# A change to a kernel

A Trainium2 kernel in Tile. Each change is traced through the code before it is run; then its result is given, and at the end why.

## The inputs

The reference program's inputs, by name, type and shape:

~~~text
x: float32 [8, 256, 256]
ctx_1024: float32 [8, 77, 256]
mask_BxSxS2_bk1: bool [8, 256, 77]
L0_attn_w_attn: float32 [256, 768]
L0_attn_b_attn: float32 [768]
L0_attn_w_proj: float32 [256, 256]
L0_attn_b_proj: float32 [256]
L0_xattn_Wq: float32 [256, 1024]
L0_xattn_Wk: float32 [256, 1024]
L0_xattn_Wv: float32 [256, 1024]
L0_xattn_Wo: float32 [1024, 256]
L0_ffn_Wg: float32 [256, 8]
L0_ffn_W1: float32 [8, 256, 1024]
L0_ffn_b1: float32 [8, 1024]
L0_ffn_W2: float32 [8, 1024, 256]
L0_ffn_b2: float32 [8, 256]
L1_attn_W_attn: float32 [768, 256]
L1_attn_b_attn: float32 [768]
L1_attn_W_proj: float32 [256, 256]
L1_attn_b_proj: float32 [256]
L1_xattn_Wq: float32 [16, 256, 64]
L1_xattn_Wk: float32 [16, 256, 64]
L1_xattn_Wv: float32 [16, 256, 64]
L1_xattn_bq: float32 [16, 64]
L1_xattn_bk: float32 [16, 64]
L1_xattn_bv: float32 [16, 64]
L1_xattn_Wo: float32 [1024, 256]
L1_xattn_bo: float32 [256]
L1_ffn_router_w: float32 [8, 256]
L1_ffn_rg: float32 [8, 256, 1024]
L1_ffn_ru: float32 [8, 256, 1024]
L1_ffn_rd: float32 [8, 1024, 256]
L1_ffn_sg: float32 [256, 2048]
L1_ffn_su: float32 [256, 2048]
L1_ffn_sd: float32 [2048, 256]
L2_attn_W_qkv: float32 [768, 256]
L2_attn_proj: float32 [16, 16, 128]
L2_attn_W_out: float32 [256, 256]
L2_attn_b_out: float32 [256]
L2_xattn_q_w: float32 [256, 256]
L2_xattn_q_b: float32 [256]
L2_xattn_kv_w: float32 [512, 256]
L2_xattn_kv_b: float32 [512]
L2_xattn_qn_w: float32 [16]
L2_xattn_qn_b: float32 [16]
L2_xattn_kn_w: float32 [16]
L2_xattn_kn_b: float32 [16]
L2_xattn_out_w: float32 [256, 256]
L2_xattn_out_b: float32 [256]
L2_ffn_router_w: float32 [256, 14]
L2_ffn_rms_w: float32 [14, 256]
L2_ffn_w1: float32 [14, 256, 512]
L2_ffn_w2: float32 [14, 512, 256]
L2_ffn_rms_w_s: float32 [2, 256]
L2_ffn_w1_s: float32 [2, 256, 512]
L2_ffn_w2_s: float32 [2, 512, 256]
L3_attn_rms_w: float32 [256]
L3_attn_in_proj_w: float32 [1288, 256]
L3_attn_conv_w: float32 [768, 4]
L3_attn_conv_b: float32 [768]
L3_attn_dt_bias: float32 [8]
L3_attn_A_log: float32 [8]
L3_attn_Dp: float32 [8]
L3_attn_norm_w: float32 [512]
L3_attn_out_proj_w: float32 [256, 512]
L3_xattn_Wq: float32 [256, 256]
L3_xattn_bq: float32 [256]
L3_xattn_Wk: float32 [256, 256]
L3_xattn_bk: float32 [256]
L3_xattn_Wv: float32 [256, 256]
L3_xattn_bv: float32 [256]
L3_xattn_Wp: float32 [256, 256]
L3_xattn_bp: float32 [256]
L3_ffn_W_exp: float32 [256, 1024]
L3_ffn_b_exp: float32 [1024]
L3_ffn_up_weights: float32 [10, 512, 2, 2]
L3_ffn_up_bias: float32 [1024]
L3_ffn_down_weights: float32 [10, 512, 2, 2]
L3_ffn_W_con: float32 [1024, 256]
L3_ffn_b_con: float32 [256]
L3_ffn_down_bias: float32 [256]
~~~

## The kernel

This version passes the check below. Parts that the changes do not touch are left out, as marked.

~~~python
import math
from contextlib import ExitStack
import concourse.bass as bass
import concourse.tile as tile
from concourse import mybir
from concourse.masks import make_identity
F32 = mybir.dt.float32
BF = mybir.dt.bfloat16
I32 = mybir.dt.int32
U32 = mybir.dt.uint32
U8 = mybir.dt.uint8
AF = mybir.ActivationFunctionType
ALU = mybir.AluOpType
AX = mybir.AxisListType
PSUM = bass.MemoryType.PSUM
DRAM = bass.MemoryType.DRAM
P = 128
NB = 8
S = 256
D = 256
NT = 16
NBLK = 4
H = 16
SC = 77
NC = NB * SC
# ... lines 26 to 47 left out
class Build:
# ... lines 49 to 55 left out
        self.wp = pool("wp", 5)
        self.sm = pool("sm", 4)
# ... lines 58 to 60 left out
        self.X = [None] * NT
# ... lines 62 to 65 left out
    def t(self, pool, shape, tag, dt=F32, bufs=None):
        self.n += 1
        return pool.tile(list(shape), dt, tag=tag, name=f"{tag}_{self.n}", **({} if bufs is None else {"bufs": bufs}))
    def ps(self):
        return self.t(self.psp, [P, 512], "ps")
    def psb(self):
        return self.t(self.psp, [P, 1024], "ps", BF)
    def copy(self, out, in_):
        self.flip ^= 1
        if self.flip:
            self.nc.vector.tensor_copy(out, in_)
        else:
            self.nc.scalar.copy(out, in_)
# ... lines 79 to 84 left out
    def mm(self, out, pairs):
        last = len(pairs) - 1
        for i, (lhsT, rhs) in enumerate(pairs):
            self.nc.tensor.matmul(out, lhsT, rhs, start=(i == 0), stop=(i == last))
    def fm(self, name):
        at, w = FM[name]
# ... lines 91 to 97 left out
    def row(self, name):
        r, at, w = ROWS[name]
        return self.rows(r)[:, at : at + w]
# ... lines 101 to 111 left out
        self.ident = self.t(c, [P, P], "ident")
# ... lines 113 to 115 left out
        self.onesb = self.t(c, [P, P], "onesb", BF)
# ... lines 117 to 146 left out
        ps = self.ps()
# ... lines 148 to 164 left out
        self.X[i] = t
# ... lines 166 to 174 left out
    def xt(self, k, i):
        return self.XT[i // 4][:, k, (i % 4) * P : (i % 4 + 1) * P]
    def xtb(self, k, b):
        return self.XT[b // 2][:, k, (b % 2) * S : (b % 2 + 1) * S]
    def transpose_to(self, out, src, n):
        rows = src.shape[0]
        ps = self.ps()
        for k in range(n):
            self.nc.tensor.transpose(ps[:, k * rows : (k + 1) * rows], src[:, k * P : (k + 1) * P], self.ident[:rows, :rows])
        self.copy(out, ps[:, : n * rows].rearrange("p (k n) -> p k n", k=n))
# ... lines 185 to 203 left out
        self.nc.vector.tensor_reduce(out, in_, AX.X, ALU.max, apply_absolute_value=True)
# ... lines 205 to 208 left out
        self.nc.scalar.activation(out, t, AF.Identity, bias=nc_)
# ... lines 210 to 221 left out
    def quant_w(self, pool, w1, w, wT, n):
        nc = self.nc
        W = self.load_w(w, 2, n * P)
# ... lines 225 to 229 left out
        for at in range(0, n, 4):
# ... lines 231 to 244 left out
        for at in range(0, n, 4):
# ... lines 246 to 258 left out
        ps = self.ps()
# ... lines 260 to 278 left out
    def l0_attn(self):
        nc, a = self.nc, self.a
        h16 = lambda t: t.rearrange("p (h d) -> p h d", d=16)
        with ExitStack() as ctx:
            w1 = ctx.enter_context(self.tc.tile_pool(name="l0a1", bufs=1))
            with self.tc.tile_pool(name="l0aw", bufs=2) as ww:
                W = self.quant_w(ww, w1, a["L0_attn_w_attn"], a["L0_attn_w_attnT"], 6)
                Wp = self.quant_w(ww, w1, a["L0_attn_w_proj"], a["L0_attn_w_projT"], 2)
            w2 = ctx.enter_context(self.tc.tile_pool(name="l0a2", bufs=2))
            w3 = ctx.enter_context(self.tc.tile_pool(name="l0a3", bufs=3))
# ... lines 289 to 311 left out
            def qkv(b):
# ... lines 313 to 385 left out
                kp = pads[0]
# ... lines 387 to 405 left out
            def weights(qd, kd, gp):
                e = [self.t(w2, [P, 8, P * (t + 1)], f"e{t}") for t in range(2)]
                for t in range(2):
                    n = P * (t + 1)
                    z = self.t(w2, [P, 8], "z")
                    for j in range(4):
# ... lines 412 to 414 left out
                        for gi in range(2):
                            hh = 4 * gi + j
# ... lines 417 to 422 left out
            def weigh(e, vd, gp, b):
# ... lines 424 to 457 left out
                po = self.ps()[:, :D].rearrange("p (t h d) -> p t h d", t=2, h=8)
# ... lines 459 to 503 left out
    def cross64(self, pre, bias, mask, row):
        nc, a = self.nc, self.a
        with ExitStack() as ctx:
            w1 = ctx.enter_context(self.tc.tile_pool(name=pre + "1", bufs=1))
            w2 = ctx.enter_context(self.tc.tile_pool(name=pre + "2", bufs=2))
            w3 = ctx.enter_context(self.tc.tile_pool(name=pre + "3", bufs=3))
# ... lines 510 to 512 left out
            Wo = self.load_w(a[pre + "_Wo"], 8, 256)
            kT = self.t(w1, [P, 8, NC], "kT")
# ... lines 515 to 541 left out
            def values(b):
                V = self.t(w2, [SC, 1024], "V")
# ... lines 544 to 554 left out
            def weights(b, qT):
                Pt = []
                for t in range(2):
# ... lines 558 to 561 left out
                    for hf in range(2):
                        two = [self.ps()[:, : 4 * SC].rearrange("p (h s) -> p h s", h=4) for par in range(2)]
# ... lines 564 to 573 left out
                        for par in range(2):
                            psv = two[par]
                            po = pr[:, 8 * hf + par : 8 * hf + 8 : 2, :]
# ... lines 577 to 605 left out
            def outputs(Pt, V, between):
                oT = self.t(w2, [P, 8, S], "oT")
                ahead = [turned(Pt, 0), turned(Pt, 1)]
                for n in range(8):
                    next(between, None)
                    po = self.ps()
# ... lines 612 to 627 left out
            V = values(0)
            for b in range(NB):
                between = queries(b + 1) if b + 1 < NB else iter(())
                oT = outputs(Pt, V, between)
                for _ in between:
                    pass
                if b + 1 < NB:
                    Pt = weights(b + 1, self.q_next)
                    V = values(b + 1)
# ... lines 637 to 676 left out
        ps = self.ps()
# ... lines 678 to 691 left out
        before = self.t(pool, [P, NT + 1, E], "before", BF)
# ... lines 693 to 697 left out
        ps = self.ps()[:, : (NT + 1) * E].rearrange("p (i e) -> p i e", e=E)
# ... lines 699 to 739 left out
        rows = self.t(pool, [P, n_tiles], "rrows", I32)
        nc.vector.tensor_scalar(rows, te, part, None, ALU.add)
        nc.vector.tensor_scalar(first, first, float(SL), None, ALU.mult)
        at = self.t(pool, [P, NT, E], "rat")
# ... lines 744 to 761 left out
        for at in range(0, n, 4 * P):
# ... lines 763 to 797 left out
        more = get(self.t(pool, [P, nb], "more", bufs=4), "_v")
# ... lines 799 to 807 left out
        W1, W2, more = expert
# ... lines 809 to 812 left out
        ps = self.ps()
# ... lines 814 to 834 left out
        ps = self.ps()
# ... lines 836 to 852 left out
    def l0_ffn(self):
        nc, a = self.nc, self.a
        with ExitStack() as ctx:
            w1 = ctx.enter_context(self.tc.tile_pool(name="l0f1", bufs=1))
            w2 = ctx.enter_context(self.tc.tile_pool(name="l0f2", bufs=2))
# ... lines 858 to 864 left out
            nc.scalar.activation(s, s, AF.Exp)
            nc.vector.tensor_scalar(s, s, 1.0, None, ALU.add)
            nc.vector.reciprocal(s, s)
# ... lines 868 to 870 left out
            for i in range(NT):
                ps = self.ps()
                nc.tensor.transpose(ps[:8, :P], comb[:, i, :], self.ident)
                cT = self.t(w2, [8, P], "combT")
                self.copy(cT, ps[:8, :P])
                po = self.ps()
                nc.tensor.matmul(po[:, :D], cT, b2, start=True, stop=True)
                nc.vector.tensor_tensor(acc[i], po[:, :D], self.X[i], ALU.add)
            slots, rows = self.route(w1, hot, 8, 256, N0)
            fetch = lambda j: self.fetch(w2, j, "L0_ffn", rows, 8, 8) if j < N0 else None
            ahead = [fetch(0), fetch(1)]
            for i in range(NT):
                self.scatter(xg, slots, i, self.X[i])
            for j in range(N0):
                self.routed_tile(w2, j, ahead[j % 2], 8, xg, eo, AF.Gelu_apprx_tanh, False, True)
                ahead[j % 2] = fetch(j + 2)
            for i in range(NT):
                self.collect(w2, eo, slots, lambda k, i: v[:, i, k : k + 1], acc, i)
    def expert(self, pool, XT, W1, W2, nf, func, src, acc, comb, e, bias, last, W3=None, between=None):
        nc = self.nc
        for blk in range(NBLK):
            if between is not None:
                between()
            hT = self.t(pool, [P, nf, 512], "hT")
            for f in range(nf):
                ps = self.ps()
                self.mm(ps, [(W1[:, k, f * P : (f + 1) * P], XT[blk][:, k, :]) for k in range(2)])
                nc.scalar.activation(hT[:, f, :], ps, func, **({"bias": bias(f)} if bias else {}))
                if W3 is not None:
# ... lines 900 to 902 left out
            for t in range(4):
# ... lines 904 to 906 left out
                if comb is None:
# ... lines 908 to 914 left out
    def combine(self, pool, hot, vals, E):
        out = []
        for k in range(2):
            o = self.t(pool, [P, NT, E], f"comb{k}")
            self.nc.vector.tensor_tensor(o, hot[k], vals[:, :, k : k + 1].to_broadcast([P, NT, E]), ALU.mult)
            out.append(o)
        self.nc.vector.tensor_tensor(out[0], out[0], out[1], ALU.add)
        return out[0]
    def scores(self, qT, kT, b, t, gp, j):
        nc = self.nc
        n = P * (t + 1)
        ps = self.ps().rearrange("p (g s) -> p g s", g=2)
        r = slice(32 * j, 32 * j + 16)
        for gi in range(2):
            g = 2 * gp + gi
            nc.tensor.matmul(
                ps[:, gi, :n], qT[r, g, b * S + t * P : b * S + (t + 1) * P], kT[r, g, b * S : b * S + n], start=True, stop=False
# ... lines 932 to 934 left out
    def l1_attn(self):
        nc, a = self.nc, self.a
        with ExitStack() as ctx:
            w1 = ctx.enter_context(self.tc.tile_pool(name="l1a1", bufs=1))
            w2 = ctx.enter_context(self.tc.tile_pool(name="l1a2", bufs=2))
# ... lines 940 to 943 left out
            mxps, vps = [], []
            for n in range(2):
                mxps.append([self.t(w1, [P, 4, 4, 32], f"mxp{n}{t}") for t in range(2)])
                for m in mxps[n]:
                    nc.gpsimd.memset(m, 0.0)
                v = self.t(w1, [P, 2, H, 32], f"vp{n}")
                nc.gpsimd.memset(v, 0.0)
                nc.gpsimd.memset(v[:, :, :, 16:17], 1.0)
                vps.append(v)
            rows = [slice(32 * j, 32 * j + 32) for j in range(4)]
            many = lambda m, n: m.unsqueeze(1).to_broadcast([P, n, m.shape[1]])
            later = self.t(w1, [P, 2 * P], "later", BF)
            nc.vector.memset(later[:, :P], 0.0)
            nc.vector.tensor_copy(later[:, P:], self.causb)
            unit = self.t(w1, [P, 2 * P], "unit", BF)
# ... lines 959 to 961 left out
            def project_in(b):
                q = self.t(w2, [P, 4, S], "qT")
                k = self.t(w2, [P, 4, S], "kT")
                for o, off in ((k, 512), (q, 0)):
                    for g in range(0, 4, 2):
                        ps = self.ps().rearrange("p (m s) -> p m s", m=2)
                        for m in range(2):
                            c = off + (g + m) * P
                            self.mm(ps[:, m, :], [(Wqk[:, n, c : c + P], self.xtb(n, b)) for n in range(2)])
                        if off:
                            nc.vector.tensor_tensor(
                                o[:, g : g + 2, :], ps, bk[:, g : g + 2].unsqueeze(2).to_broadcast([P, 2, S]), ALU.add
                            )
                        else:
                            for m in range(2):
                                nc.scalar.activation(o[:, g + m, :], ps[:, m, :], AF.Identity, bias=bq[:, g + m : g + m + 1])
                v = vps[b % 2]
                ps = self.ps()
                for t in range(2):
                    self.mm(ps[:, t * D : (t + 1) * D], [(self.xt(n, 2 * b + t), Wv[:, n, :]) for n in range(2)])
                nc.vector.tensor_tensor(
                    v[:, :, :, :16],
                    ps.rearrange("p (t h d) -> p t h d", t=2, h=H),
                    self.row("l1_bv").rearrange("p (h d) -> p h d", h=H).unsqueeze(1).to_broadcast([P, 2, H, 16]),
                    ALU.add,
                )
                return q, k, v
            def shift(b, q, k):
                q2 = self.t(w2, [P, 4, S], "q2")
                for t in range(2):
                    n = P * (t + 1)
                    mxp = mxps[b % 2][t]
                    for gs in ((0, 1, 2, 3),) if t == 0 else ((0, 1), (2, 3)):
                        ps = mats(gs, n)
                        for j in range(4):
                            nc.tensor.matmul(ps[j], self.identb, many(later[:, 2 * P - n :], len(gs)), start=True, stop=False)
                        for i, g in enumerate(gs):
                            for j, r in enumerate(rows):
                                nc.tensor.matmul(
                                    ps[j][:, i, :], q[r, g, t * P : (t + 1) * P], k[r, g, :n], start=False, stop=(g == gs[-1])
                                )
                        for j in range(4):
                            nc.vector.tensor_reduce(
                                mxp[:, gs[0] : gs[-1] + 1, j, 16], ps[j], AX.X, ALU.max, negate=True
                            )
                    pt = self.ps().rearrange("p (g s) -> p g s", g=4)
                    for g in range(4):
                        nc.tensor.transpose(pt[:, g, :], mxp[:, g].rearrange("p j d -> p (j d)"), self.ident)
                    c = slice(t * P, (t + 1) * P)
                    nc.vector.tensor_tensor(q2[:, :, c], pt, q[:, :, c], ALU.add)
                return q2
            def weights(q2, k):
                e = {}
                for c, gs in ((0, (0, 1)), (0, (2, 3)), (1, (0, 1, 2, 3))):
# ... lines 1016 to 1019 left out
                    for i, g in enumerate(gs):
                        for j, r in enumerate(rows):
                            nc.tensor.matmul(
                                ps[j][:, i, :], k[r, g, c * P : (c + 1) * P], q2[r, g, c * P :], start=False, stop=(g == gs[-1])
                            )
                    o = self.t(w2, [P, 4, len(gs), n], "e", bufs=5)
                    for j in range(4):
                        nc.scalar.activation(o[:, j], ps[j], AF.Exp, scale=0.25)
                    for i, g in enumerate(gs):
                        e[c, g] = o[:, :, i, :]
                return e
            def weigh(b, e, v):
                o = self.t(w2, [P, 4, S], "oT")
                for gp in range(2):
                    ps = self.ps().rearrange("p (g s) -> p g s", g=2)
                    for i in range(2):
                        g = 2 * gp + i
                        for c in range(2):
                            for j, r in enumerate(rows):
                                nc.tensor.matmul(
                                    ps[r, i, c * P :], v[:, c, 4 * g + j, :], e[c, g][:, j, :], start=(c == 0), stop=(c == 1)
                                )
                    self.copy(o[:, 2 * gp : 2 * gp + 2, :], ps)
                self.heads_out(b, o, Wp, "l1_bo", w2)
            q, k, v = project_in(0)
            q2 = shift(0, q, k)
            for b in range(NB):
                e = weights(q2, k)
                prev = (b, e, v)
                if b + 1 < NB:
# ... lines 1050 to 1056 stand in the diff
            for g in range(4):
# ... lines 1058 to 1064 stand in the diff
    def project(self, i, o, W, row, pool):
        oT = self.t(pool, [P, 2, P], "oT2")
        self.transpose_to(oT, o, 2)
        res = self.add_row(i, self.row(row))
        ps = self.ps()
        self.mm(ps[:, :D], [(oT[:, k, :], W[:, k, :]) for k in range(2)])
        self.finish(i, ps[:, :D], res)
    def l1_ffn(self):
        nc, a = self.nc, self.a
        CAP, SLOTS = 320, 2560
        with ExitStack() as ctx:
            w1 = ctx.enter_context(self.tc.tile_pool(name="l1f1", bufs=1))
            w2 = ctx.enter_context(self.tc.tile_pool(name="l1f2", bufs=2))
# ... lines 1078 to 1083 left out
            nc.vector.tensor_tensor(s, s, r.unsqueeze(2).to_broadcast([P, NT, 8]), ALU.mult)
# ... lines 1085 to 1088 left out
            nc.vector.reciprocal(den, den)
            cum, _ = self.rank(w1, hot, 8)
            wk, dst, src = [], [], []
            for k in range(2):
# ... lines 1093 to 1096 left out
                nc.vector.tensor_reduce(slot, m, AX.X, ALU.add)
# ... lines 1098 to 1109 left out
                wk.append(w), dst.append(di), src.append(si)
            for i in range(NT):
                self.scatter(xg, dst, i, self.X[i])
            acc = self.accs(w1)
            for hf in range(2):
                c = slice(hf * 1024, (hf + 1) * 1024)
# ... lines 1116 to 1118 left out
                self.expert(w2, self.XT, Wg, Wd, 8, AF.Silu, acc if hf else self.X, acc, None, 0, None, False, W3=Wu)
            for e in range(8):
# ... lines 1121 to 1131 left out
                for f in range(8):
                    c = slice(f * P, (f + 1) * P)
# ... lines 1134 to 1139 left out
                for at, n in parts:
                    ps = self.ps()
                    self.mm(ps[:n, :D], [(hT[:, f, at : at + n], Wd[:, f, :]) for f in range(8)])
                    y = self.t(w2, [P, D], "y", bufs=3)
                    self.copy(y[:n, :], ps[:n, :D])
                    nc.sync.dma_start(eo[e * CAP + at : e * CAP + at + n, :], y[:n, :])
            for i in range(NT):
                for k in range(2):
                    y = self.t(w2, [P, D], f"gy{k}", bufs=3)
                    nc.gpsimd.indirect_dma_start(
                        out=y[:],
                        out_offset=None,
                        in_=eo[:],
                        in_offset=bass.IndirectOffsetOnAxis(ap=src[k][:, i : i + 1], axis=0),
# ... lines 1154 to 1230 stand in the diff
        bc = lambda t: t[:rows].unsqueeze(2).to_broadcast([rows, n, 16])
        bw = lambda t: t[:rows].unsqueeze(1).to_broadcast([rows, n, 16])
        m = self.t(self.sm, [P, 32], "hm")[:, :n]
        nc.vector.tensor_reduce(m[:rows], q, AX.X, ALU.add)
        nc.vector.tensor_scalar(m[:rows], m[:rows], 1.0 / 16, None, ALU.mult)
        nc.vector.tensor_tensor(q, q, bc(m), ALU.subtract)
        sq = self.t(pool, [P, 512], "sq")[:rows, : n * 16].rearrange("p (n d) -> p n d", d=16)
        nc.scalar.activation(sq, q, AF.Square)
        v = self.t(self.sm, [P, 32], "hv")[:, :n]
        nc.vector.tensor_reduce(v[:rows], sq, AX.X, ALU.add)
        self.rsqrt(v[:rows], v[:rows], 1.0 / 16, 1e-6)
        nc.vector.tensor_tensor(q, q, bc(v), ALU.mult)
        nc.gpsimd.tensor_tensor(q, q, bw(wb[:, 0:16]), ALU.mult)
        nc.gpsimd.tensor_tensor(q, q, bw(wb[:, 16:32]), ALU.add)
    def l2_xattn(self):
        nc, a = self.nc, self.a
        with ExitStack() as ctx:
            w1 = ctx.enter_context(self.tc.tile_pool(name="l2x1", bufs=1))
            w2 = ctx.enter_context(self.tc.tile_pool(name="l2x2", bufs=2))
            W = self.load_w(a["L2_xattn_W"], 2, 1024)
# ... lines 1251 to 1257 stand in the diff
                nc.gpsimd.memset(z, 0.0)
            for z in kpad + vps:
                nc.gpsimd.memset(z[:, :, 16:17], 1.0)
            rows = [slice(32 * j, 32 * j + 32) for j in range(4)]
            kT = self.t(w1, [P, 4, NC], "kT")
            for n, at in enumerate(range(0, NC, P)):
# ... lines 1264 to 1275 stand in the diff
                ps = self.ps()
                self.mm(ps[:SC, :D], [(self.cT[:, k, b * SC : (b + 1) * SC], W[:, k, 512:768]) for k in range(2)])
                nc.vector.tensor_tensor(
                    v[:SC, :, :16],
                    ps[:SC, :D].rearrange("p (h d) -> p h d", h=H),
                    self.row("l2x_kvb")[:SC, D:].rearrange("p (h d) -> p h d", h=H),
                    ALU.add,
                )
                q = self.t(w2, [P, 2, D], "q")
                ps = self.ps()
                for t in range(2):
                    self.mm(ps[:, t * D : (t + 1) * D], [(self.xt(k, 2 * b + t), W[:, k, :256]) for k in range(2)])
                nc.vector.tensor_tensor(
                    q,
                    ps.rearrange("p (t n) -> p t n", t=2),
                    self.row("l2x_qb").unsqueeze(1).to_broadcast([P, 2, D]),
                    ALU.add,
                )
                self.head_norm(w2, q.rearrange("p t (h d) -> p (t h) d", d=16), 32, self.row("l2x_qn"))
                qp = qpad[b % 3]
                qh = q.rearrange("p t (h d u) -> p t h d u", h=H, u=2)
                ev, od = qh[:, :, :, :, 0], qh[:, :, :, :, 1]
                cs = lambda n: rope[:, :, n, :].unsqueeze(2).to_broadcast([P, 2, H, 8])
                for c, (x, y, op) in enumerate(((0, 1, ALU.subtract), (1, 0, ALU.add))):
                    u1 = self.t(w2, [P, 2, H, 8], "u1")
                    u2 = self.t(w2, [P, 2, H, 8], "u2")
                    eng = nc.vector if c else nc.gpsimd
                    eng.tensor_tensor(u1, ev, cs(x), ALU.mult)
# ... lines 1304 to 1317 stand in the diff
                            nc.tensor.matmul(
# ... lines 1319 to 1328 stand in the diff
                e = []
                for gp in range(2):
                    ps = [self.ps()[:SC].rearrange("p (g s) -> p g s", g=2) for j in range(4)]
                    for i in range(2):
                        for j, r in enumerate(rows):
                            g = 2 * gp + i
                            nc.tensor.matmul(
                                ps[j][:, i, :], kT[r, g, b * SC : (b + 1) * SC], q2[r, g, :], start=True, stop=True
                            )
                    o = self.t(w2, [SC, 4, 2, S], "e", bufs=3)
                    for j in range(4):
                        nc.scalar.activation(o[:, j], ps[j], AF.Exp, scale=0.25)
                    e.append(o)
                return e
            def weigh(b, e, v):
                o = self.t(w2, [P, 4, S], "oT")
                for gp in range(2):
                    ps = self.ps().rearrange("p (g s) -> p g s", g=2)
                    for i in range(2):
                        for j, r in enumerate(rows):
                            h = 4 * (2 * gp + i) + j
                            nc.tensor.matmul(ps[r, i, :], v[:SC, h, :], e[gp][:, j, i, :], start=True, stop=True)
                    self.copy(o[:, 2 * gp : 2 * gp + 2, :], ps)
                self.heads_out(b, o, W[:, :, 768:1024], "l2x_ob", w2)
            ahead = [queries(0), queries(1)]
            q2 = shift(0, ahead[0][0])
            for b in range(NB):
                e, v = weights(b, q2), ahead[0][1]
                ahead.pop(0)
# ... lines 1358 to 1365 stand in the diff
        out = []
        for i in range(NT):
            if i % 4 == 0:
                out.append(self.t(pool, [P, 2, 512], f"xr{i // 4}"))
            x = self.t(self.tmp, [P, D], "xb")
            self.nc.gpsimd.tensor_scalar(x, self.X[i], r[:, i : i + 1], 1.0, ALU.mult, ALU.mult)
            if each is not None:
                each(i, x)
            self.transpose_to(out[-1][:, :, (i % 4) * P : (i % 4 + 1) * P], x, 2)
        return out
    def l2_ffn(self):
        nc, a = self.nc, self.a
        self.l3_hold()
        with ExitStack() as ctx:
            w1 = ctx.enter_context(self.tc.tile_pool(name="l2f1", bufs=1))
# ... lines 1381 to 1389 left out
            nc.vector.reciprocal(den, den)
            nc.vector.tensor_tensor(v[:, :, 0:2], v[:, :, 0:2], den.to_broadcast([P, NT, 2]), ALU.mult)
# ... lines 1392 to 1394 left out
            with ExitStack() as inner:
                w3 = inner.enter_context(self.tc.tile_pool(name="l2fs", bufs=1))
                w4 = inner.enter_context(self.tc.tile_pool(name="l2fh", bufs=2))
                xr = self.normed_xT(w3, 1.1920929e-07, lambda i, x: self.scatter(xg, slots, i, x))
                for n in range(2):
                    t = self.t(self.wp, [P, 2048], "w")
# ... lines 1401 to 1407 left out
                    self.expert(
                        w4, xr, W1, W2, 4, AF.Silu, acc if n else self.X, acc, None, 0, None, False,
                        between=lambda: next(prep, None),
                    )
            w2 = ctx.enter_context(self.tc.tile_pool(name="l2f2", bufs=2))
            fetch = lambda j: self.fetch(w2, j, "L2_ffn", rows, 4, 2) if j < N2 else None
            ahead = [fetch(0), fetch(1)]
            for j in range(N2):
                next(prep, None)
                self.routed_tile(w2, j, ahead[j % 2], 4, xg, eo, AF.Silu, True, False)
                ahead[j % 2] = fetch(j + 2)
# ... lines 1419 to 1422 left out
    def l3_attn(self):
        nc, a = self.nc, self.a
        with ExitStack() as ctx:
            w1 = ctx.enter_context(self.tc.tile_pool(name="l3a1", bufs=1))
            w2 = ctx.enter_context(self.tc.tile_pool(name="l3a2", bufs=2))
            w3 = ctx.enter_context(self.tc.tile_pool(name="l3a3", bufs=3))
# ... lines 1429 to 1431 left out
            Wo = self.load_w(a["L3_attn_Wo"], 4, 256)
            Wt = self.t(w1, [P, 2, 8], "Wt")
            nc.sync.dma_start(Wt, Wi[:, 1280:].rearrange("(k p) n -> p k n", p=P))
            for w, name, n in ((Wz, "l3_rw", 2), (Wx, "l3_rw", 2), (Wt, "l3_rw", 2), (Wo, "l3_nw", 4)):
# ... lines 1436 to 1445 left out
            maskb = self.t(w1, [P, 3, P], "maskb", BF)
# ... lines 1447 to 1449 left out
            bt = lambda t: t.unsqueeze(1).to_broadcast([P, NT, 8])
# ... lines 1451 to 1455 left out
            nc.vector.tensor_tensor(z, ps, bt(self.row("l3_dtb")), ALU.add)
            nc.scalar.activation(u, z, AF.Abs)
            nc.scalar.activation(u, u, AF.Exp, scale=-1.0)
            nc.vector.tensor_scalar(s2, u, 2.0, None, ALU.add)
            nc.vector.reciprocal(s2, s2)
# ... lines 1461 to 1469 left out
            nc.scalar.activation(na, self.row("l3_al"), AF.Exp)
# ... lines 1471 to 1482 left out
            for b in range(NB):
                xp = self.t(w2, [P, 6, S + 3], "xpad")
                nc.gpsimd.memset(xp[:, :, 0:3], 0.0)
                for c in range(0, 6, 2):
# ... lines 1487 to 1495 left out
                    self.copy(xp[:, c : c + 2, 3:], ps.rearrange("p (m s) -> p m s", m=2))
# ... lines 1497 to 1508 left out
                for t in range(2):
# ... lines 1510 to 1513 left out
                    zs.append(o)
                xd = self.t(w2, [P, 2, 8, 64], "xd")
                xs = self.t(w1, [P, 2, 8, 64], "xs")
                for t in range(2):
                    ps = self.ps()
                    for c in range(4):
                        nc.tensor.transpose(ps[:, c * P : (c + 1) * P], cv[:, c, t * P : (t + 1) * P], self.ident)
                    pv = ps.rearrange("p (h d) -> p h d", h=8)
                    bc = lambda v: v.unsqueeze(2).to_broadcast([P, 8, 64])
                    nc.vector.tensor_tensor(xd[:, t], pv, bc(dt[:, 2 * b + t, :]), ALU.mult)
                    nc.vector.tensor_tensor(xs[:, t], pv, bc(self.row("l3_dp")), ALU.mult)
# ... lines 1525 to 1528 left out
                self.copy(G, ps[:, :384])
                py = [self.ps() for t in range(2)]
                for h in range(8):
                    ps = self.ps()
                    col = lambda t: ad[:, 2 * b + t, h : h + 1].to_broadcast([P, P])
# ... lines 1534 to 1536 left out
                    E = self.t(w3, [P, 384], "E")
                    for t, c in ((0, slice(0, S)), (1, slice(S, 384))):
                        nc.scalar.activation(E[:, c], ps[:, c], AF.Exp, bias=ncs[:, 2 * b + t, h : h + 1])
                    nc.vector.tensor_tensor(E, E, G, ALU.mult)
                    hs = slice(h * 64, (h + 1) * 64)
                    self.mm(py[0][:, hs], [(E[:, :P], xd[:, 0, h, :])])
                    self.mm(py[1][:, hs], [(E[:, P:S], xd[:, 0, h, :]), (E[:, S:], xd[:, 1, h, :])])
                for t in range(2):
# ... lines 1545 to 1549 left out
                    r2 = self.t(self.sm, [P, 1], "r2")
# ... lines 1551 to 1555 left out
                    nc.gpsimd.tensor_tensor(x2, self.X[i], self.X[i], ALU.add)
                    ps = self.ps()
                    self.mm(ps[:, :D], [(yT[:, k, :], Wo[:, k, :]) for k in range(4)])
# ... lines 1559 to 1563 left out
        rows = q.shape[0]
# ... lines 1565 to 1573 left out
    def l3_xattn(self):
        nc, a = self.nc, self.a
        with ExitStack() as ctx:
            w1 = ctx.enter_context(self.tc.tile_pool(name="l3x1", bufs=1))
            w2 = ctx.enter_context(self.tc.tile_pool(name="l3x2", bufs=2))
            W = self.load_w(a["L3_xattn_W"], 2, 1024)
# ... lines 1580 to 1585 left out
            for b in range(NB):
                kv = self.t(w2, [P, 513], "kv")
# ... lines 1588 to 1604 left out
                nc.vector.tensor_tensor(
                    q,
                    ps.rearrange("p (t n) -> p t n", t=2),
                    self.row("l3x_bq").unsqueeze(1).to_broadcast([P, 2, D]),
# ... lines 1609 to 1611 left out
                for t in range(2):
# ... lines 1613 to 1617 left out
                    z = self.t(self.sm, [P, 2, 8], "z")
                    nc.vector.reciprocal(z, ps[:, :, P:])
                    o = self.t(w2, [P, D], "o")
                    for g in range(2):
                        nc.vector.tensor_tensor(
                            o[:, g * P : (g + 1) * P].rearrange("p (h d) -> p h d", h=8),
                            ps[:, g, :P].rearrange("p (h d) -> p h d", h=8),
                            z[:, g, :].unsqueeze(2).to_broadcast([P, 8, 16]),
# ... lines 1626 to 1628 left out
                    self.project(2 * b + t, o, W[:, :, 768:1024], "l3x_bp", w2)
    def l3_hold(self):
        if self.l3w is not None:
# ... lines 1632 to 1637 left out
    def l3_prep(self, pool):
# ... lines 1639 to 1668 left out
        ps = self.ps()
        for f in range(8):
            nc.tensor.transpose(ps[:, f : f + 1], ub[0:1, f * P : (f + 1) * P], self.ident[0:1, 0:1])
        nc.vector.tensor_tensor(bu, ps[:, :8], self.fm("l3f_ub"), ALU.add)
        for f in range(0, 8, 2):
            ps = self.ps()
            for m in range(2):
                for k in range(2):
                    nc.tensor.transpose(
                        ps[:, m * D + k * P : m * D + (k + 1) * P], dn[:, k, (f + m) * P : (f + m + 1) * P], self.ident
                    )
            self.copy(wd[:, f : f + 2, :], ps.rearrange("p (m n) -> p m n", m=2))
    def l3_ffn(self):
        nc = self.nc
        new = self.l3_hold()
        with ExitStack() as ctx:
            w1 = ctx.enter_context(self.tc.tile_pool(name="l3f1", bufs=1))
            w2 = ctx.enter_context(self.tc.tile_pool(name="l3f2", bufs=2))
# ... lines 1687 to 1690 left out
            bias = self.t(w1, [P, D], "bias")
            nc.vector.tensor_tensor(bias, self.row("l3f_bc"), self.row("l3f_bd"), ALU.add)
            acc = self.accs(w1)
            for i in range(NT):
                nc.gpsimd.tensor_tensor(acc[i], self.X[i], bias, ALU.add)
            self.expert(w2, self.XT, up, wd, 8, AF.Gelu, acc, acc, None, 0, lambda f: bu[:, f : f + 1], True)
    def store(self, out):
        o = out.rearrange("b (t p) d -> (b t) p d", p=P)
        for i in range(NT):
            self.nc.sync.dma_start(o[i], self.X[i])
LAYERS = ("l0_attn", "l0_xattn", "l0_ffn", "l1_attn", "l1_xattn", "l1_ffn", "l2_attn", "l2_xattn", "l2_ffn", "l3_attn", "l3_xattn", "l3_ffn")
def build(tc, a, out, layers=LAYERS):
    with ExitStack() as ctx:
        g = Build(tc, a, ctx)
        g.setup()
        g.load_x()
        for l in layers:
            if l == "l0_xattn":
                g.cross64("L0_xattn", False, None, None)
            elif l == "l1_xattn":
                g.cross64("L1_xattn", True, a["mask"], g.row("l1x_bo"))
# ... lines 1712 to 1714 left out
def layout(inp):
    import numpy as np
    g = {k: np.asarray(v) for k, v in inp.items()}
    T = lambda w: np.ascontiguousarray(w.T)
    cols = lambda v: np.ascontiguousarray(v.reshape(-1, P).T)
    def pad16(w):
        o = np.zeros(w.shape[:-1] + (16, 32), w.dtype)
        o[..., :16] = w.reshape(w.shape[:-1] + (16, 16))
        return o.reshape(w.shape[:-1] + (512,))
    fm = np.zeros((P, NFM), np.float32)
    def put(name, v):
        at, w = FM[name]
        assert v.shape == (P, w), (name, v.shape)
# ... lines 1728 to 1736 left out
    for n in "qkv":
        put(f"l1x_b{n}", cols(g[f"L1_xattn_b{n}"].reshape(-1)))
    put("l2f_rw", cols(g["L2_ffn_rms_w_s"].reshape(-1)))
    put("l3_rw", cols(g["L3_attn_rms_w"]))
    put("l3_nw", cols(g["L3_attn_norm_w"]))
    put("l3_cw", np.ascontiguousarray(g["L3_attn_conv_w"].reshape(6, P, 4).transpose(1, 0, 2).reshape(P, 24)))
    put("l3_cb", cols(g["L3_attn_conv_b"]))
    put("l3f_ub", cols(g["L3_ffn_up_bias"]))
    rows = np.zeros((NROW, ROWW), np.float32)
    def putr(name, v):
        r, at, w = ROWS[name]
# ... lines 1748 to 1753 left out
    putr("l2_bo", g["L2_attn_b_out"])
    putr("l2x_qb", g["L2_xattn_q_b"])
    putr("l2x_kvb", g["L2_xattn_kv_b"])
    putr("l2x_ob", g["L2_xattn_out_b"])
    putr("l2x_qn", np.concatenate([g["L2_xattn_qn_w"], g["L2_xattn_qn_b"]]))
    putr("l2x_kn", np.concatenate([g["L2_xattn_kn_w"], g["L2_xattn_kn_b"]]))
# ... lines 1760 to 1765 left out
    putr("l3x_bkv", np.concatenate([g["L3_xattn_bk"], g["L3_xattn_bv"]]))
    putr("l3x_bp", g["L3_xattn_bp"])
    inv = np.float32(1.0) / np.float32(10000.0) ** (np.arange(0, 16, 2, dtype=np.float32) / np.float32(16))
    ang = np.arange(S, dtype=np.float32)[:, None] * inv[None, :]
    rope = np.stack([np.cos(ang), np.sin(ang)], 1).astype(np.float32)
    o = {
        "x": g["x"],
        "ctxT": T(g["ctx_1024"].reshape(NC, D)),
# ... lines 1774 to 1785 left out
    for n in ("q", "k", "v"):
        o[f"L1_xattn_W{n}"] = np.ascontiguousarray(g[f"L1_xattn_W{n}"].transpose(1, 0, 2).reshape(D, 1024))
    def table(*ws):
        part = lambda w: w.reshape(w.shape[0], -1, P, w.shape[-1]).transpose(0, 2, 1, 3).reshape(w.shape[0] * P, -1)
        return np.ascontiguousarray(np.concatenate([part(w) for w in ws], 1))
    o["L0_ffn_W1t"] = table(g["L0_ffn_W1"])
    o["L0_ffn_W2t"] = table(g["L0_ffn_W2"])
    o["L0_ffn_v"] = table(g["L0_ffn_b1"][:, :, None])
    o["L2_ffn_Wt"] = table(g["L2_ffn_w1"], g["L2_ffn_w2"])
    o["L2_ffn_v"] = table(g["L2_ffn_rms_w"][:, :, None])
    o["L0_attn_w_attnT"] = T(g["L0_attn_w_attn"])
    o["L0_attn_w_projT"] = T(g["L0_attn_w_proj"])
    w = T(g["L1_attn_W_attn"])
    o["L1_attn_Wqk"] = np.concatenate([pad16(w[:, :256]), pad16(w[:, 256:512])], 1)
    o["L1_attn_Wv"] = np.ascontiguousarray(w[:, 512:])
# ... lines 1801 to 1810 stand in the diff
    o["L3_attn_Wo"] = T(g["L3_attn_out_proj_w"])
    o["L3_xattn_W"] = np.concatenate([T(g[f"L3_xattn_W{n}"]) for n in "qkvp"], 1)
    o["L3_ffn_WcT"] = T(g["L3_ffn_W_con"])
    o["L3_ffn_b_exp"] = g["L3_ffn_b_exp"].reshape(1, 1024)
    o["L3_ffn_up"] = np.ascontiguousarray(g["L3_ffn_up_weights"].transpose(0, 2, 3, 1).reshape(10, 4 * 512))
    o["L3_ffn_dn"] = np.ascontiguousarray(g["L3_ffn_down_weights"].transpose(0, 2, 3, 1).reshape(10, 4 * 512))
    return o
def kernel(**inputs):
    import concourse.bacc as bacc
    import numpy as np
    from concourse.bass_utils import run_bass_kernel_spmd
    arrays = {f"in_{n}": np.ascontiguousarray(v) for n, v in layout(inputs).items()}
    nc = bacc.Bacc("TRN2", target_bir_lowering=False, num_devices=1)
    a = {
        n[3:]: nc.dram_tensor(n, v.shape, mybir.dt.from_np(v.dtype), kind="ExternalInput").ap()
        for n, v in arrays.items()
    }
    out = nc.dram_tensor("out_dram", (NB, S, D), F32, kind="ExternalOutput").ap()
# ... lines 1829 to 1832 left out
~~~

## The check

Each version is built for the chip and then run in the instruction-level simulator with its race detector on. The run must end, and the outputs must be finite and agree with the reference within bounds. A version can fail by a data race, a semaphore race, a deadlock, NaN or inf, wrong values, a read of memory that it has not written, or a refusal by the build. The simulator fills memory that was never written with NaN and refuses most reads of bytes that still belong to an earlier tile. Tile gives a tile its slot at its first write; tiles of one tag take their slots in the order in which the code first writes them, while other ready work may be reordered; a deadlock over slots is found when the kernel is built. The race detector takes semaphore waits and drains, with what follows from them, as order. Queue order serves between TensorE's matmuls and transposes, except in the row-tile case below; on another engine it does not order a compute instruction's write after an earlier compute instruction's read, whatever the distance. It also counts as data races, when nothing orders them, two engines on one PSUM bank and 32-partition quadrant, reads included; two matmuls from different row tiles of one tiling mode into one bank and quadrant; and two Pool instructions in which different Q7 cores both read or both write the same 16 partitions, the cores being counted from each operand's start partition. A wait on an engine's compute instruction covers its earlier compute instructions. Most reads of SBUF or PSUM bytes last written under another tensor's name are refused, padding included.

## Change 1, to the kernel above

~~~diff
--- before.py
+++ after.py
@@ -1050,7 +1050,7 @@
                     q, k, v = project_in(b + 1)
                     q2 = shift(b + 1, q, k)
                 weigh(*prev)
-    def heads_out(self, b, oT, W, row, pool):
+    def heads_out(self, b, oT, W, row, pool, eps=None):
         nc = self.nc
         for t in range(2):
             ps = self.ps()
@@ -1058,7 +1058,11 @@
                 nc.tensor.transpose(ps[:, g * P : (g + 1) * P], oT[:, g, t * P : (t + 1) * P], self.ident)
             ph = ps.rearrange("p (h d) -> p h d", h=H)
             rz = self.t(self.sm, [P, H], "rz")
-            nc.vector.reciprocal(rz, ph[:, :, 16])
+            if eps is None:
+                nc.vector.reciprocal(rz, ph[:, :, 16])
+            else:
+                nc.vector.tensor_scalar(rz, ph[:, :, 16], eps, None, ALU.add)
+                nc.vector.reciprocal(rz, rz)
             o = self.t(pool, [P, H, 16], "o")
             nc.vector.tensor_tensor(o, ph[:, :, :16], rz.unsqueeze(2).to_broadcast([P, H, 16]), ALU.mult)
             self.project(2 * b + t, o.rearrange("p h d -> p (h d)"), W, row, pool)
@@ -1154,77 +1158,105 @@
                     )
                     nc.vector.scalar_tensor_tensor(acc[i], y, wk[k][:, i : i + 1], acc[i], ALU.mult, ALU.add)
                 self.layernorm(i, acc[i])
-    def elu1(self, pool, out, ps, shape):
-        nc = self.nc
-        m = self.t(pool, shape, "elu")
-        nc.scalar.activation(m, ps, AF.Relu, scale=-1.0)
-        nc.scalar.activation(m, m, AF.Exp, scale=-1.0)
-        nc.vector.scalar_tensor_tensor(out, ps, 0.0, m, ALU.max, ALU.add)
     def l2_attn(self):
         nc, a = self.nc, self.a
         with ExitStack() as ctx:
+            w1 = ctx.enter_context(self.tc.tile_pool(name="l2a1", bufs=1))
             w2 = ctx.enter_context(self.tc.tile_pool(name="l2a2", bufs=2))
-            w3 = ctx.enter_context(self.tc.tile_pool(name="l2a3", bufs=4))
             W = self.load_w(a["L2_attn_W"], 2, 768)
-            pj = self.t(self.wp, [P, 2048], "w").rearrange("p (g h f) -> p g h f", g=2, h=8)
-            nc.sync.dma_start(pj.rearrange("p g h f -> p g (h f)"), a["L2_attn_pj"].rearrange("g p n -> p g n"))
+            pj = self.t(w1, [P, 2, 2, P], "pj")
+            nc.sync.dma_start(pj, a["L2_attn_pj"])
             Wo = self.load_w(a["L2_attn_Wo"], 2, 256)
+            vps = []
+            for n in range(2):
+                v = self.t(w1, [P, 2, H, 32], f"vp{n}")
+                nc.gpsimd.memset(v, 0.0)
+                nc.gpsimd.memset(v[:, :, :, 16:17], 1.0)
+                vps.append(v)
+            neg1 = self.t(w1, [P, 1], "neg1")
+            nc.vector.memset(neg1, -1.0)
+            ones = self.t(w1, [1, 512], "ones", BF)
+            nc.vector.memset(ones, 1.0)
+            rows = [slice(32 * j, 32 * j + 32) for j in range(4)]
+            place = lambda h: (h // 8, (h % 8) // 2, h % 2)
+            def project_in(b):
+                qk = []
+                for n in range(2):
+                    ps = self.ps().rearrange("p (m s) -> p m s", m=2)
+                    for m in range(2):
+                        c = (2 * n + m) * P
+                        self.mm(ps[:, m, :], [(W[:, k, c : c + P], self.xtb(k, b)) for k in range(2)])
+                    o = self.t(w2, [P, 2, S], "qk"[n])
+                    self.copy(o, ps)
+                    qk.append(o)
+                v = vps[b % 2]
+                ps = self.ps()
+                for t in range(2):
+                    self.mm(ps[:, t * D : (t + 1) * D], [(self.xt(k, 2 * b + t), W[:, k, 512:768]) for k in range(2)])
+                self.copy(v[:, :, :, :16], ps.rearrange("p (t h d) -> p t h d", t=2, h=H))
+                return qk[0], qk[1], v
+            def features(two):
+                ps = [self.ps().rearrange("p (i n) -> p i n", i=2) for j in range(4)]
+                for j in range(4):
+                    nc.tensor.matmul(
+                        ps[j].rearrange("p i n -> p (i n)"), self.onesb[0:1, :], ones, start=True, stop=False
+                    )
+                for i in range(2):
+                    for j, r in enumerate(rows):
+                        lhsT, rhs = two(i, r)
+                        nc.tensor.matmul(ps[j][:, i, :], lhsT, rhs, start=False, stop=(i == 1))
+                f = self.t(w2, [P, 4, 2, S], "f", bufs=4)
+                for j in range(4):
+                    nc.scalar.activation(f[:, j], ps[j], AF.Exp, bias=neg1)
+                    nc.vector.scalar_tensor_tensor(f[:, j], ps[j], 1.0, f[:, j], ALU.max, ALU.min)
+                return f
+            def keys(kT):
+                return [
+                    features(lambda g, r: (kT[r, g, t * P : (t + 1) * P], pj[r, g].rearrange("p u f -> p (u f)")))
+                    for t in range(2)
+                ]
+            def sums(kp, v):
+                ps = self.ps().rearrange("p (g f) -> p g f", g=4)
+                for h0 in range(0, H, 4):
+                    for t in range(2):
+                        for n, r in enumerate(rows):
+                            g, j, u = place(h0 + n)
+                            nc.tensor.matmul(
+                                ps[r, h0 // 4, :], v[:, t, h0 + n, :], kp[t][:, j, g, u * P : (u + 1) * P],
+                                start=(t == 0), stop=(t == 1),
+                            )
+                o = self.t(w2, [P, 4, P], "kvT")
+                self.copy(o, ps)
+                return o
+            def turn(kvT):
+                kv = self.t(w2, [P, H, 32], "kv")
+                self.transpose_to(
+                    kv.rearrange("p (g j) d -> p g (j d)", g=4), kvT.rearrange("p g f -> p (g f)"), 4
+                )
+                return kv
+            def weigh(qp, kv):
+                o = self.t(w2, [P, 4, S], "oT")
+                for gp in range(2):
+                    ps = self.ps().rearrange("p (g s) -> p g s", g=2)
+                    for i in range(2):
+                        for n, r in enumerate(rows):
+                            h = 4 * (2 * gp + i) + n
+                            g, j, u = place(h)
+                            nc.tensor.matmul(ps[r, i, :], kv[:, h, :], qp[g][:, j, u, :], start=True, stop=True)
+                    self.copy(o[:, 2 * gp : 2 * gp + 2, :], ps)
+                return o
+            q, k, v = project_in(0)
+            kp = keys(k)
             for b in range(NB):
-                qk = self.t(w2, [P, 4, S], "qk")
-                for n in range(0, 4, 2):
-                    ps = self.ps()
-                    for m in range(2):
-                        self.mm(
-                            ps[:, m * S : (m + 1) * S],
-                            [(W[:, k, (n + m) * P : (n + m + 1) * P], self.xtb(k, b)) for k in range(2)],
-                        )
-                    self.copy(qk[:, n : n + 2, :], ps.rearrange("p (m s) -> p m s", m=2))
-                v = self.t(w2, [P, 2, H, 17], "v")
-                nc.gpsimd.memset(v[:, :, :, 16:17], 1.0)
-                for t in range(2):
-                    ps = self.ps()
-                    self.mm(ps[:, :D], [(self.xt(k, 2 * b + t), W[:, k, 512:768]) for k in range(2)])
-                    self.copy(v[:, t, :, :16], ps[:, :D].rearrange("p (h d) -> p h d", h=H))
-                kv = self.t(w2, [P, H, 17], "kv")
-                for hq in range(4):
-                    g, h0 = hq // 2, 4 * (hq % 2)
-                    kp = []
-                    for t in range(2):
-                        ps = self.ps()
-                        self.mm(
-                            ps,
-                            [(qk[:, 2 + g, t * P : (t + 1) * P], pj[:, g, h0 : h0 + 4, :].rearrange("p h f -> p (h f)"))],
-                        )
-                        o = self.t(w3, [P, 512], "kp")
-                        self.elu1(w3, o, ps, [P, 512])
-                        kp.append(o)
-                    ps = self.ps()[:, : 4 * 17].rearrange("p (h d) -> p h d", h=4)
-                    for hh in range(4):
-                        self.mm(
-                            ps[:, hh, :],
-                            [(kp[t][:, hh * P : (hh + 1) * P], v[:, t, 4 * hq + hh, :]) for t in range(2)],
-                        )
-                    self.copy(kv[:, 4 * hq : 4 * hq + 4, :], ps)
-                po = [self.ps()[:, : H * 17].rearrange("p (h d) -> p h d", h=H) for t in range(2)]
-                for hp in range(8):
-                    g = hp // 4
-                    ps = self.ps()
-                    for m in range(2):
-                        self.mm(ps[:, m * S : (m + 1) * S], [(pj[:, g, (2 * hp + m) % 8, :], qk[:, g, :])])
-                    qp = self.t(w3, [P, 512], "kp")
-                    self.elu1(w3, qp, ps, [P, 512])
-                    for m in range(2):
-                        h = 2 * hp + m
-                        for t in range(2):
-                            c = m * S + t * P
-                            self.mm(po[t][:, h, :], [(qp[:, c : c + P], kv[:, h, :])])
-                for t in range(2):
-                    z = self.t(self.sm, [P, H], "z")
-                    nc.vector.tensor_scalar(z, po[t][:, :, 16], 1e-8, None, ALU.add)
-                    nc.vector.reciprocal(z, z)
-                    o = self.t(w2, [P, H, 16], f"o{t}")
-                    nc.vector.tensor_tensor(o, po[t][:, :, :16], z.unsqueeze(2).to_broadcast([P, H, 16]), ALU.mult)
-                    self.project(2 * b + t, o.rearrange("p h d -> p (h d)"), Wo, "l2_bo", w2)
+                kvT = sums(kp, v)
+                qp = [features(lambda u, r: (pj[r, g, u, :], q[r, g, :])) for g in range(2)]
+                kv = turn(kvT)
+                if b + 1 < NB:
+                    q, k, v = project_in(b + 1)
+                o = weigh(qp, kv)
+                if b + 1 < NB:
+                    kp = keys(k)
+                self.heads_out(b, o, Wo, "l2_bo", w2, 1e-8)
     def head_norm(self, pool, q, n, wb):
         nc = self.nc
         rows = q.shape[0]
@@ -1251,7 +1283,7 @@
             rope = self.t(w1, [P, 2, 2, 8], "rope")
             nc.sync.dma_start(rope, a["rope"].rearrange("(t p) c d -> p t c d", p=P))
             qpad = [self.t(w1, [P, 2, H, 32], f"qpad{n}") for n in range(3)]
-            kpad = [self.t(w1, [P, H, 32], f"kpad{n}") for n in range(2)]
+            kpad = [self.t(w1, [P, H, 32], f"kpad{n}") for n in range(3)]
             mxps = [self.t(w1, [P, 4, 4, 32], f"mxp{n}") for n in range(2)]
             vps = [self.t(w1, [P, H, 32], f"vp{n}") for n in range(3)]
             for z in qpad + kpad + mxps + vps:
@@ -1264,12 +1296,11 @@
                 m = min(P, NC - at)
                 ps = self.ps()
                 self.mm(ps[:m, :D], [(self.cT[:, k, at : at + m], W[:, k, 256:512]) for k in range(2)])
-                kv = self.t(w2, [P, D], "kk")
-                nc.vector.tensor_tensor(kv[:m], ps[:m, :D], self.row("l2x_kvb")[:m, :D], ALU.add)
-                kh = kv[:m].rearrange("p (h d) -> p h d", h=H)
+                kp = kpad[n % 3]
+                kh = kp[:m, :, :16]
+                hd = lambda v: v.rearrange("p (h d) -> p h d", h=H)
+                nc.vector.tensor_tensor(kh, hd(ps[:m, :D]), hd(self.row("l2x_kvb")[:m, :D]), ALU.add)
                 self.head_norm(w2, kh, H, self.row("l2x_kn"))
-                kp = kpad[n % 2]
-                nc.gpsimd.tensor_copy(kp[:m, :, :16], kh)
                 self.transpose_to(kT[:, :, at : at + m], kp[:m].rearrange("p h d -> p (h d)"), 4)
             def queries(b):
                 v = vps[b % 3]
@@ -1304,14 +1335,13 @@
                     eng.tensor_tensor(u2, od, cs(y), ALU.mult)
                     eng.tensor_tensor(qp[:, :, :, c:16:2], u1, u2, op)
                 return qp, v
-            def shift(b, qp):
+            def shift(b, qp, between=None):
                 qT = self.t(w2, [P, 4, S], "qT")
                 q2 = self.t(w2, [P, 4, S], "q2")
                 for t in range(2):
                     self.transpose_to(qT[:, :, t * P : (t + 1) * P], qp[:, t].rearrange("p h d -> p (h d)"), 4)
-                for t in range(2):
-                    c = slice(t * P, (t + 1) * P)
-                    mxp = mxps[t]
+                tiles = [slice(t * P, (t + 1) * P) for t in range(2)]
+                for t, c in enumerate(tiles):
                     ps = [self.ps()[:, : 4 * SC].rearrange("p (g s) -> p g s", g=4) for j in range(4)]
                     for g in range(4):
                         for j, r in enumerate(rows):
@@ -1319,10 +1349,13 @@
                                 ps[j][:, g, :], qT[r, g, c], kT[r, g, b * SC : (b + 1) * SC], start=True, stop=True
                             )
                     for j in range(4):
-                        nc.vector.tensor_reduce(mxp[:, :, j, 16], ps[j], AX.X, ALU.max, negate=True)
+                        nc.vector.tensor_reduce(mxps[t][:, :, j, 16], ps[j], AX.X, ALU.max, negate=True)
+                if between is not None:
+                    between()
+                for t, c in enumerate(tiles):
                     pt = self.ps().rearrange("p (g s) -> p g s", g=4)
                     for g in range(4):
-                        nc.tensor.transpose(pt[:, g, :], mxp[:, g].rearrange("p j d -> p (j d)"), self.ident)
+                        nc.tensor.transpose(pt[:, g, :], mxps[t][:, g].rearrange("p j d -> p (j d)"), self.ident)
                     nc.vector.tensor_tensor(q2[:, :, c], pt, qT[:, :, c], ALU.add)
                 return q2
             def weights(b, q2):
@@ -1358,8 +1391,9 @@
                 if b + 2 < NB:
                     ahead.append(queries(b + 2))
                 if b + 1 < NB:
-                    q2 = shift(b + 1, ahead[0][0])
-                weigh(b, e, v)
+                    q2 = shift(b + 1, ahead[0][0], lambda: weigh(b, e, v))
+                else:
+                    weigh(b, e, v)
     def normed_xT(self, pool, eps, each=None):
         r = self.t(pool, [P, NT], "rms")
         self.rsqrt(r, self.meansq(pool), 1.0 / D, eps)
@@ -1801,10 +1835,10 @@
     o["L1_attn_Wp"] = T(g["L1_attn_W_proj"])
     o["L1_ffn_rw"] = T(g["L1_ffn_router_w"])
     o["L2_attn_W"] = T(g["L2_attn_W_qkv"])
-    pj = np.zeros((2, 8, 16, 8, 128), np.float32)
+    pj = np.zeros((4, 2, 16, 2, 2, 128), np.float32)
     for h in range(H):
-        pj[h // 8, h % 8, :, h % 8, :] = g["L2_attn_proj"][h]
-    o["L2_attn_pj"] = pj.reshape(2, P, 8 * 128)
+        pj[h % 8 // 2, h % 2, :, h // 8, h % 2, :] = g["L2_attn_proj"][h]
+    o["L2_attn_pj"] = pj.reshape(P, 2, 2, 128)
     o["L2_attn_Wo"] = T(g["L2_attn_W_out"])
     o["L2_xattn_W"] = np.concatenate([T(g["L2_xattn_q_w"]), T(g["L2_xattn_kv_w"]), T(g["L2_xattn_out_w"])], 1)
     o["L3_attn_Wi"] = T(g["L3_attn_in_proj_w"])
~~~

### Trace

1. Hunks in order.
- `heads_out`: new `eps` argument; `tensor_scalar` from PSUM `ph[:, :, 16]` into `rz`, then `reciprocal` in place.
- `l2_attn` rewritten: `elu1` and pool `l2a3` removed; new `w1` tiles `pj` [P,2,2,128], `vp0`, `vp1`, `neg1`, `ones` [1,512] bf16; `w2` tags `q`, `k`, `f` (bufs 4), `kvT`, `kv`, `oT`; row-tiled and column-tiled matmuls into tag `ps`.
- `l2_xattn`: `kpad` grows to 3.
- Key loop: add and `head_norm` work in place on `kp[:m, :, :16]`; the Pool copy goes.
- `shift`: split in two loops with `between()` in the middle.
- Main loop: `weigh` runs inside `shift`.
- `layout`: `pj` becomes (4,2,16,2,2,128), reshaped to [128,2,2,128].

2. `heads_out` with `eps`. One PSUM tensor input, an immediate, an fp32 SBUF output: legal on VectorE. `reciprocal(rz, rz)` follows on the same engine and reads what the previous line wrote, a dependency Tile tracks on the tile `rz`. The removed code formed the same `z + 1e-8`, inverted.

3. Layout of `pj`. Partition = 32·(h%8//2) + 16·(h%2) + d, free index [g = h//8, u = h%2, f]. For h=11: j=1, u=1, g=1, partitions 48..63. In `kT[:, g, :]` feature row (h%8)·16+d = 48+d for h=11, which agrees. Rows 32..47 (head 10) at u=1 are zero, so a K=32 contraction over `rows[1]` with `pj[r, 1, 1, :]` picks head 11 alone. `place(11)` = (1,1,1), the same triple.

4. `project_in`. n=0: c=0,128 gives q; n=1: c=256,384 gives k; tags "q" and "k". Each `mm` group closes before the next `start=True` in that bank, so only bits of a finished group are cleared. The v copy fills columns 0..15 of `vps[b % 2]`; column 16 is 1 and 17..31 are 0 from the memsets, so all 32 columns are written before `sums`. `project_in(b+2)` rewrites the buffer after `sums` of trip b in program order, a write-after-read that Tile tracks.

5. Arithmetic of `features`. With x the projection, PSUM holds x+1. `Exp` with `bias=neg1` gives e^x; `scalar_tensor_tensor` gives min(max(x+1, 1), e^x). For x=2: min(3, 7.39)=3. For x=-1: min(1, 0.37)=0.37. That equals elu(x)+1. For x above about 88 the Exp overflows to inf before the min; the input scale is not printed, and the old form never exponentiated a positive value. A remote possibility.

6. Accumulation flags in `features`. The seed matmul has `start=True`, lhsT `self.onesb[0:1, :]` [1,128], rhs `ones` [1,512], both bf16 at partition 0. It clears the bank's bits on four quadrants and sets all 512 columns on 128 partitions. The i=0 and i=1 matmuls (`start=False`, M=128, N=256) then add onto 1.0 in columns 0..255 and 256..511. The content of `onesb` is set in lines left out.

7. Does the seed collide with the accumulating matmuls? The seed reads operands at partition 0 with K=1, so its row tile starts at row 0. The matmul into `ps[j]` reads `rows[j]`, K=32, row tile 32j. For j=1,2,3, bank `ps[j]` therefore receives a write from row tile 0 and then from row tile 32, 64 or 96, all four quadrants, both with M=128. The Trainium skill, "TensorE: Matmul & The Clock Gate", states that the row position follows the operands' start partition in strips of 32, and that matmuls in distinct row groups run concurrently. A K=1 operand occupies one 32-row strip, the same shape as K=32 with 128 columns, so both fall in one tiling mode.

8. Is anything ordering them? Issue order: seeds into banks j=0,1,2,3, then i=0 for j=0..3. Both sides are TensorE instructions; Tile gives two of those queue order only, and the check does not accept queue order across row tiles of one tiling mode in one bank and quadrant. No wait is printed between the seed loop and the `two(i, r)` loop. The Trainium skill, "PSUM — Partial Sum Buffer", states that different row tiles may not access one bank at once and that software has to synchronise them. The seeds in `l1_attn` differ: `self.identb` contracts over 128 partitions, the full-array mode. First occurrence: `kp = keys(k)` before trip 0, t=0, seed into `ps[1]` against the matmul on `kT[32:64, 0, 0:128]`. How the builder rounds K=1 to a tile size is not printed; on the printed operands this is an unordered pair in one bank and quadrant.

9. ScalarE and VectorE both read `ps[j]`. The VectorE op also reads `f[:, j]`, written by the activation, so a wait separates them for each j, and different j are different banks.

10. Slots of `f`, bufs 4. Order of first writes: kp(0) two tiles, qp(0) two tiles, kp(1) two tiles. kp(1) takes the slots of kp(0), released after `sums` of trip 0. qp(1) needs those of qp(0), released after `weigh` of trip 0, which needs `kv` and no further slot of `f`. Trips 4 and 7 repeat this; trip 7 asks for no further keys. No cycle. Space: `f` is 4·2·256·4 = 8 KiB × 4 = 32 KiB; `q`,`k` 8 KiB, `kvT`,`kv` 8 KiB, `oT` 8 KiB, `w1` about 11 KiB; the resident total cannot be formed.

11. `sums`. Output `ps[r, h0//4, :]`, M=32, quadrant n, K=128. Per quadrant: t=0 start, t=1 accumulate, then the next h0 starts; one open group per quadrant at a time. For h0=8, n=3: h=11, `kp[t][:, 1, 1, 128:256]`, head 11. All 512 columns on 128 partitions are written before the copy. `turn` yields `kv[f, 4g+j, d]`, matching h = h0+n.

12. `weigh`. `qp[g][:, j, u, :]` is [f, S] for head 8g+2j+u; the lambda is called within its own comprehension step, so `g` and `t` bind correctly. `kv[:, h, :]` is [128,32], K=128, column tiles only. Row 16 is the normaliser, rows 17..31 are zero, and `heads_out` reads head 4g+n at `ph[:, h]`.

13. `l2_xattn` keys. NC=616, n=0..4, m=128,128,128,128,104, buffers 0,1,2,0,1. All three `kpad` tiles are covered by the memset loops. The add overwrites `[:m, :, :16]` before `head_norm`; column 16 stays 1. The last transpose reads `kp[:104]` only.

14. `shift` split. `mxps[0]` and `mxps[1]` are separate tiles, both reduced before either transpose. The eight score banks are released by the reduces, so `weigh` holds no PSUM against them. `weigh(b)` touches `e`, `v`, `oT`; the lambda runs within trip b. `qT` (bufs 2) lives across `weigh` with one slot spare.

15. Weighing. Indices, flags, slots and first writes close. The overflow of step 5 depends on data and is unlikely. The pair of steps 7 and 8 is present on every schedule and is met at the first `keys` call of `l2_attn`; it rests on K=1 sharing the 32-row mode. The forecast is a PSUM bank conflict reported as a data race.

Verdict before the run: it fails with a data race (chance of passing: 27 in 100).

### Result

The version failed with a data race.

~~~text
PsumBankConflict: PSUM bank conflict (core 0): PE WRITE(ps_5472_19982) and the earlier PE WRITE(ps_5472_19982) both use PSUM bank 7, partitions 0-31, and nothing orders them: the earlier instruction is PE instruction #10120 and engine PE is only synchronized with PE instructions through #10112. PSUM collision: two Tensor Engine matmuls from different row tiles (stationary operands at SBUF partitions 0 and 32, tiling mode 32x128) write the same PSUM bank quadrant (partitions 0-127 and 0-127) without ordering. The PE array runs different row tiles of one tiling mode concurrently; on trn2 this is NRT error 1004 (PSUM_COLLISION) at 4 or more fp32 columns per matmul and silently wrong sums at 1-2 columns.
Prior Instruction I-19986 :  PE Matmult out=[dt.float32@ps_5472_19982_set:[[512, 128], [1, 512]]] in=[dt.bfloat16@ones_5465_19959_set:[[512, 1], [1, 512]], dt.bfloat16@onesb_3_82_set:[[128, 1], [1, 128]]] start_tensor_calc=True stop_tensor_calc=False tile_size=(32, 128) tile_position=(0, 0) ldweights=False 
Current Instruction I-19990 :  PE Matmult out=[dt.float32@ps_5472_19982_set:[[512, 128], [1, 256]]] in=[dt.float32@pj_5460_19947_set+16384:[[512, 32], [1, 256]], dt.float32@k_5469_19973_set+16384:[[512, 32], [1, 128]]] start_tensor_calc=False stop_tensor_calc=False tile_size=(32, 128) tile_position=(32, 0) 
~~~

## Trying a fix

Steps 7 and 8 found it: the prior write is the K=1 seed of `ones` and `onesb` at position (0, 0), the current one the `pj`/`k` matmul at (32, 0), both in mode 32x128. A repair has to seed outside that mode, as `l1_attn` does with `self.identb`.

~~~diff
--- before.py
+++ after.py
@@ -1176,5 +1176,5 @@
             neg1 = self.t(w1, [P, 1], "neg1")
             nc.vector.memset(neg1, -1.0)
-            ones = self.t(w1, [1, 512], "ones", BF)
+            ones = self.t(w1, [P, 512], "ones", BF)
             nc.vector.memset(ones, 1.0)
             rows = [slice(32 * j, 32 * j + 32) for j in range(4)]
@@ -1200,5 +1200,5 @@
                 for j in range(4):
                     nc.tensor.matmul(
-                        ps[j].rearrange("p i n -> p (i n)"), self.onesb[0:1, :], ones, start=True, stop=False
+                        ps[j].rearrange("p i n -> p (i n)"), self.identb, ones, start=True, stop=False
                     )
                 for i in range(2):
~~~

The seed now contracts over 128 partitions, so no second row tile of mode 32x128 writes the bank; the seeds of `l1_attn` take this form and pass. Identity times ones still puts 1.0 in all 512 columns, and `ones` reserves the same 1 KiB per partition. That `identb` holds the identity rests on a left-out line. The remaining risks are the overflow of step 5 and a fault hidden behind this one. Chance of passing: 86 in 100.

The patched version passed the check.

The run bears out the step's row-tile pair and the patch cures the fault: it adds no wait and gives up no part of the change; it was not run on a chip. The cause's "has to seed outside that mode" is too strong: a seed read at partition 32j would share the row tile of bank `ps[j]`'s other matmuls. That `identb` holds the identity rested on a left-out line; the outputs agree with it.

## Why change 1 failed

The rule comes from the message, and the Trainium skill, "PSUM — Partial Sum Buffer", agrees: matmuls from different row tiles of one tiling mode need a wait or an explicit drain between writes to one bank and quadrant. The removed `l2_attn` needed none, since its matmuls contracted over 128 partitions.

A run on a chip may go wrong if the two writes overlap in time: that page reports error 1004 from 4 fp32 columns up, and these write 512 and 256. This spacing, with three matmuls between the two, was not run on a chip.

The trace in hindsight. Steps 7 and 8 decided it, and step 8 named the reported pair.

The rounding of K=1 to a 32-row tile was an inference in step 7 and left open in step 8; the message's tile size settles it. The content of `onesb`, on which step 6 rested, no longer matters, because the patched version seeds through `identb`.

The second suspicion, the `Exp` overflow of step 5, stands unchanged in the patched version, which gave finite outputs within the bounds in the simulator on these inputs. It was no ground for a failure on these inputs.

To carry over. Where several matmuls write one PSUM bank and quadrant and any of them contracts over fewer than 128 partitions, work out the row tile and tiling mode of every writer of that bank. A one-partition operand has a row tile too: here K=1 became the 32-row tile at row 0.
